# A change to a kernel

A Trainium2 kernel in raw Bass. Each change is traced through the code before it is run; then its result is given, and at the end why.

## The inputs

The reference program's inputs, by name, type and shape:

~~~text
x: float32 [1250, 768]
src: int32 [20000]
dst: int32 [20000]
edge_type_8: int32 [20000]
edge_weight: float32 [20000]
L0_gnn_W1: float32 [768, 2048]
L0_gnn_att_src1: float32 [4, 512]
L0_gnn_att_dst1: float32 [4, 512]
L0_gnn_b1: float32 [2048]
L0_gnn_W2: float32 [2048, 768]
L0_gnn_att_src2: float32 [1, 768]
L0_gnn_att_dst2: float32 [1, 768]
L0_gnn_b2: float32 [768]
L1_gnn_W1: float32 [8, 768, 768]
L1_gnn_root1: float32 [768, 768]
L1_gnn_b1: float32 [768]
L1_gnn_W2: float32 [8, 768, 768]
L1_gnn_root2: float32 [768, 768]
L1_gnn_b2: float32 [768]
L2_gnn_Wd: float32 [768, 24]
L2_gnn_bd: float32 [24]
L2_gnn_Wu: float32 [24, 768]
L2_gnn_bu: float32 [768]
L2_gnn_W1: float32 [768, 256]
L2_gnn_b1: float32 [256]
L2_gnn_W2: float32 [256, 768]
L2_gnn_b2: float32 [768]
L3_gnn_W: float32 [64, 64]
L3_gnn_attn_l: float32 [1, 12, 64]
L3_gnn_attn_r: float32 [1, 12, 64]
L3_gnn_W_res: float32 [64, 64]
~~~

## The kernel

This version passes the check below. Parts that the changes do not touch are left out, as marked.

~~~python
from contextlib import ExitStack
import concourse.bass as bass
from concourse import mybir
F32 = mybir.dt.float32
F32R = mybir.dt.float32r
BF16 = mybir.dt.bfloat16
F16 = mybir.dt.float16
I32 = mybir.dt.int32
ALU = mybir.AluOpType
ACT = mybir.ActivationFunctionType
AX_X = mybir.AxisListType.X
P = 125
# ... lines 13 to 16 left out
    def mark(self, ins):
        ins.then_inc(self.done, 1)
        self.k += 1
# ... lines 20 to 25 left out
        self.before = self.base + self.k
# ... lines 27 to 30 left out
def build(nc, a, out):
    N, D = a["x"].shape
    E, = a["src"].shape
    NT = N // P
    KD = D // 128
# ... lines 36 to 81 left out
    with ExitStack() as ctx:
# ... lines 83 to 88 left out
        bank = [ctx.enter_context(nc.psum_tensor(f"bank{i}", [128, 512], F32)) for i in range(8)]
# ... lines 90 to 123 left out
        def placed(name, at, *shape, dt=F32R):
# ... lines 125 to 135 left out
            return v.rearrange(f"p ({' '.join(names)}) -> p {' '.join(names)}", **dict(zip(names, shape)))
# ... lines 137 to 174 left out
        H_AT = [node, 2 * node]
        H_HI = 2 * node + NT * C0
        HT_AT = node + NT * C0 + 2 * C0
        SCORE_AT = H_HI + NT * C0
# ... lines 179 to 188 left out
        S_ROW = W2_SET[1] + 2 * W2C
# ... lines 190 to 196 left out
        def cut(at, *shape, dt=F32, parts=128):
# ... lines 198 to 206 left out
            if len(shape) > 1:
                v = v.rearrange(f"p ({' '.join(names)}) -> p {' '.join(names)}", **dict(zip(names, shape)))
            return v
        node_a = cut(0, NT, D, parts=P)
        node_b = cut(node, NT, D, parts=P)
        xT = cut(2 * node, KD, N)
        rest = fixed
        mask = cut(rest, NT, N, parts=P)
# ... lines 215 to 279 left out
        h_raw = [cut(o, NT, C0, parts=P) for o in H_AT]
# ... lines 281 to 286 left out
        mask_slot = [cut(S_ROW + N, N, parts=P), cut(SCORE_AT + 2 * N, N, parts=P)]
# ... lines 288 to 297 left out
        al3 = cut(rest + NT * N + node, 2, NT, H3, parts=P)
        at = rest + NT * N + node + 2 * NT * H3
        att3 = cut(at, KD, 2, 2)
        logit3 = cut(at + 4 * KD, KD, 2, 2)
# ... lines 302 to 335 left out
        mask_d = dram("mask_d", [N, N])
        own_mask_d = dram("own_mask_d", [N, N])
        h_d = dram("h_d", [H0, N, C0])
# ... lines 339 to 368 left out
        w3_cleared, w3_loaded, w3_turned, w3T_ready = sem("w3_cleared"), sem("w3_loaded"), sem("w3_turned"), sem("w3T_ready")
# ... lines 370 to 372 left out
        mask_stored, mask_loaded = [sem(f"mask_stored{i}") for i in range(2)], sem("mask_loaded")
# ... lines 374 to 379 left out
        bulk_loaded = sem("bulk_loaded")
# ... lines 381 to 387 left out
        group_taken, acc_loaded, acc_ready, x_saved = sem("group_taken"), sem("acc_loaded"), sem("acc_ready"), [sem(f"x_saved{i}") for i in range(2)]
        edge_ready, keys_ready, above_ready = sem("edge_ready"), sem("keys_ready"), sem("above_ready")
        sums_made, sums_taken, bins_ready = sem("sums_made"), sem("sums_taken"), sem("bins_ready")
        held_made, held_taken, first_ready = sem("held_made"), sem("held_taken"), sem("first_ready")
        rank_made, rank_taken = sem("rank_made"), sem("rank_taken")
        order_filled, order_placed, order_loaded = sem("order_filled"), sem("order_placed"), sem("order_loaded")
        pool_done = sem("pool_done")
        own_stored = [sem("own_stored_first"), sem("own_stored_rest")]
        weight_high, weight_low = sem("weight_high"), sem("weight_low")
        h_stored = [sem(f"h_stored{i}") for i in range(4)]
        h_loaded, feature_high, feature_low = sem("h_loaded"), sem("feature_high"), sem("feature_low")
        al_done, al_turned, al_ready = sem("al_done"), sem("al_turned"), sem("al_ready")
        mask_in, score_high, hT_high = [sem(f"mask_in{i}") for i in range(2)], sem("score_high"), sem("hT_high")
        dense_high, dense_low = sem("dense_high"), sem("dense_low")
        mm_made, mm_taken = sem("mm_made"), sem("mm_taken")
        sqrt_in, sqrt_done = sem("sqrt_in"), sem("sqrt_done")
# ... lines 404 to 409 stand in the diff
        def next_phase(eng):
            n = phases[eng] = phases.get(eng, 0) + 1
            eng.drain().then_inc(phase_end, 1)
            eng.wait_ge(phase_end, 5 * n)
        def arrive(eng):
            phases[eng] = phases.get(eng, 0) + 1
            eng.drain().then_inc(phase_end, 1)
        def unit(u):
            return u + 1 + PRE
        def piece(u, c):
            return 3 * u + c + 1 + 3 * PRE
        counts = {}
        def tick(name, by=1):
            counts[name] = counts.get(name, 0) + by
            return counts[name]
# ... lines 425 to 451 left out
        def dve_scale(dve, chain, t, to, tiles):
# ... lines 453 to 455 left out
            for d in tiles:
                dve.tensor_scalar(to[:, d], t[:, d], moments[:, d, 0:1], rstd[:, d:d + 1], op0=ALU.subtract, op1=ALU.mult).then_inc(ln_done, 1)
# ... lines 458 to 466 left out
        def dve_x_low(dve, c, k):
            dve.wait_ge(dense_high, c * KD + k + 1)
            dve.tensor_tensor(x0_lo[k][:, X_CUTS[c]], x0_raw[:, k, X_CUTS[c]], x0_hi[k][:, X_CUTS[c]].bitcast(F32), op=ALU.subtract).then_inc(dense_low, 1)
        def act_w1_high(act, h, k):
            act.wait_ge(w_in_loaded, 16 * (h + 1))
            if h >= 2:
                act.wait_ge(h_made, unit((h - 1) * NT - 1))
            act.copy(w1_hi[h % 2][:, k], w1_raw[h % 2][:, k]).then_inc(weight_high, 1)
        def dve_w1_low(dve, h, k):
            dve.wait_ge(weight_high, h * KD + k + 1)
            dve.tensor_tensor(w1_lo[h % 2][:, k], w1_raw[h % 2][:, k], w1_hi[h % 2][:, k].bitcast(F32), op=ALU.subtract).then_inc(weight_low, 1)
        def act_w2_high(act, h, k):
            act.wait_ge(w_out_loaded, 16 * (KC0 * h + 1))
            act.copy(w2_hi[h % 2][:, k], w2_raw[h % 2][:, k]).then_inc(weight_high, 1)
        def dve_w2_low(dve, h, k):
            dve.wait_ge(weight_high, H0 * KD + h * KC0 + k + 1)
            dve.tensor_tensor(w2_lo[h % 2][:, k], w2_raw[h % 2][:, k], w2_hi[h % 2][:, k].bitcast(F32), op=ALU.subtract).then_inc(weight_low, 1)
        def act_h_high(act, h, t):
            act.wait_ge(h_loaded, 16 * (NT * h + 1))
            if h:
                act.wait_ge(agg_made, unit(h * NT - 1))
            act.copy(h_hi[t], h_raw[h % 2][:, t]).then_inc(feature_high, 1)
        def dve_h_low(dve, h, t):
            dve.wait_ge(feature_high, h * NT + t + 1)
            dve.tensor_tensor(h_lo[h % 2][t], h_raw[h % 2][:, t], h_hi[t].bitcast(F32), op=ALU.subtract).then_inc(feature_low, 1)
        def pe_row_turn(pe, h, to):
            pe.transpose(to, al_s[:, h * NT:(h + 1) * NT], ident[0:P, 0:P]).then_inc(al_turned, 1)
        def act_row_turn(act, h, at):
            act.wait_ge(al_turned, h + 1)
            act.activation(alT[:, h % 2, 0:P], at, ACT.Copy, scale=-1.0).then_inc(al_ready, 1)
        def pe_s_row(pe, h, b0):
            pe.wait_ge(al_ready, h + 1)
            for t in range(NT):
                pe.matmul(bank[b0 + t // 4][0:P, (t % 4) * P:(t % 4 + 1) * P], ident[0:NT, t:t + 1].to_broadcast([NT, P]), alT[:, h % 2, 0:P],
                          start=True, stop=True).then_inc(s_spread, 1)
        def act_s_row(act, h, b0):
            if h:
                act.wait_ge(score_masked, unit(h * NT - 1))
            for c in range(3):
                ins = act_spread(act, h * NT, c, b0, s_row, s_row_low)
            ins.then_inc(s_row_ready, 1)
        def act_take_high(act, u):
            act.wait_ge(agg_made, unit(u - 2))
            for c, (t0, nt) in enumerate(PARTS):
                act.wait_ge(score_turned, piece(u, c))
                act.copy(tsc_hi[:, u % 2, t0:t0 + nt], bank[c][0:P, 0:nt * P].rearrange("p (t n) -> p t n", n=P)).then_inc(score_high, 1)
        def dve_take_low(dve, u):
            for c, (t0, nt) in enumerate(PARTS):
                dve.wait_ge(score_high, 3 * u + c + 1)
                dve.tensor_tensor(tsc_lo[:, u % 2, t0:t0 + nt], bank[c][0:P, 0:nt * P].rearrange("p (t n) -> p t n", n=P),
                                  tsc_hi[:, u % 2, t0:t0 + nt].bitcast(F32), op=ALU.subtract).then_inc(turned_taken, 1)
        def dve_mask(dve, chain, u):
# ... lines 519 to 525 stand in the diff
                pe.wait_ge(turned_taken, piece(u, c))
                for t in range(t0, t0 + nt):
                    if u % NT == 0:
                        if u < H0 * NT:
                            pe.wait_ge(feature_low, u + t + 1)
                        else:
                            pe.wait_ge(dense_low, 2 * KD + t + 1)
                    for b, hi, lo in zip(banks, high(t), low_part(t)):
                        w = hi.shape[-1]
                        for i, (x, y) in enumerate(((tsc_hi, hi), (tsc_hi, lo), (tsc_lo, hi))):
                            ins = pe.matmul(bank[b][0:P, 0:w], x[:, u % 2, t], y, start=(t == 0 and i == 0), stop=(t == NT - 1 and i == 2))
            ins.then_inc(agg_made, 1)
        def pe_hidden_turn(pe, u):
            pe.wait_ge(hidden_ready, unit(u))
            pe.wait_ge(hT_ready, unit(u - 1))
            for k in range(KC0):
# ... lines 542 to 563 left out
        def act_wide_high(act, t):
            act.wait_ge(part_taken, unit((H0 - 1) * NT + t))
            act.copy(wide_hi[t], node_a[:, t]).then_inc(dense_high, 1)
# ... lines 567 to 581 left out
        def dve_part(dve, u):
            d = u % NT
            dve.wait_ge(part_made, unit(u))
            for g in range(2):
                v = node_a[:, d, g * HD:(g + 1) * HD]
# ... lines 587 to 591 left out
        def dve_unit_mask(dve, chain, u, lag, d, sc, mask_row, srow, srow_low, ald, between=None):
# ... lines 593 to 613 left out
        def pe_unit_sum(pe, u, tsc, banks, feats):
            pe.wait_ge(agg_taken, unit(u - 2))
            for c, (t0, nt) in enumerate(PARTS):
                pe.wait_ge(turned_taken, piece(u, c))
                for t in range(t0, t0 + nt):
                    for b, f in zip(banks, feats(t)):
# ... lines 620 to 708 left out
        def make_tile(dve, k, before, free, dst, w, hi, lo):
# ... lines 710 to 713 left out
            dve.scalar_tensor_tensor(lo, gathered[:, k], w, hi.bitcast(F32), op0=ALU.mult, op1=ALU.subtract).then_inc(tile_ready, 1)
# ... lines 715 to 718 left out
        def add_group(dve, bank_at, d, taken, used):
# ... lines 720 to 722 left out
            for h in range(2):
                v = node_b[:, bass.ds(d, 1), h * HD:(h + 1) * HD].rearrange("p o c -> p (o c)")
# ... lines 725 to 760 left out
        def pe_tile(pe, k, at, hi, lo, first, last):
            for i, rows in enumerate((hi, lo)):
# ... lines 763 to 797 left out
                with pe.Fori(runs[d], runs[d + 1]) as j:
                    for k in range(GT):
                        pe.wait_ge(tile_ready, (j + past) * GT + (HB * GT + k + 1))
                        pe_tile(pe, k, SUM_BANKS[d % 3], hi_slot[k], lo_slot[k], False, False)
                for h in range(2):
                    ins = pe.matmul(bank[SUM_BANKS[d % 3] + h][0:P, 0:HD], zeros[0:1, 0:P], zeros[0:1, 0:HD], start=False, stop=True)
                ins.then_inc(sum_made, 1)
                if d + 2 < NT:
                    if d:
                        pe.wait_ge(sum_taken, c * NT + d)
                    for h in range(2):
                        pe_root_half(pe, d + 2, h)
                between(d)
        block = ctx.enter_context(nc.Block())
        @block.sync
# ... lines 813 to 825 stand in the diff
                sp.dma_start(w1_raw[h % 2], W1[:, :, h * C0:(h + 1) * C0]).then_inc(w_in_loaded, 16)
            def load_att(h):
                for i, v in enumerate((a["L0_gnn_att_src1"], a["L0_gnn_att_dst1"])):
                    sp.dma_start(att_rows[h % 2][:, i], spread(v[h, :], P)).then_inc(att_loaded, 16)
            def load_b1(h):
                sp.dma_start(b1_row, spread(a["L0_gnn_b1"][h * C0:(h + 1) * C0], P)).then_inc(b1_loaded, 16)
# ... lines 832 to 842 stand in the diff
                sp.wait_ge(weight_taken, 12 * (d + 1))
                sp.dma_start(wadj_d[d], wt[:, d % 2].rearrange("p s c -> p (s c)")).then_inc(wadj_stored[d % 2], 16)
            sp.wait_ge(inv_ready, 1)
            for i in range(4):
                w = min(WIN, P - WIN * i)
                sp.dma_start(inv_d.rearrange("(d n r) o -> n d (r o)", n=P, r=R)[WIN * i:WIN * i + w],
                             inv_count[0:w].rearrange("p (d i) r -> p d i r", i=4)[:, :, i]).then_inc(inv_stored, 16)
            for i in range(2):
                sp.wait_ge(wadj_stored[i], 16 * NT // 2)
            load_w1(1)
            next_phase(sp)
            load_att(1)
            for q in range(H0 * NT):
                h, n = divmod(q, NT)
                sp.wait_ge(h_ready, q + 1)
# ... lines 858 to 918 left out
            for d in range(NT):
                sp.wait_ge(ln_done, d + 1)
                sp.dma_start(x_d[d * P:(d + 1) * P, :], node_b[:, d]).then_inc(x_saved[d % 2], 16)
# ... lines 922 to 929 left out
            next_phase(sp)
            for v, t in ((wd, a["L2_gnn_Wd"].rearrange("(k p) c -> p k c", p=128)), (wu, a["L2_gnn_Wu"]),
                         (bd_col, a["L2_gnn_bd"].rearrange("(p o) -> p o", o=1)), (bu_row, spread(a["L2_gnn_bu"], P)),
                         (gw1, a["L2_gnn_W1"].rearrange("(k p) c -> p k c", p=128)), (gb1_row, spread(a["L2_gnn_b1"], P))):
                sp.dma_start(v, t).then_inc(bulk_loaded, 16)
            sp.dma_start(wadj.rearrange("p d s c -> p d (s c)"), wadj_d.rearrange("d p c -> p d c")).then_inc(wadj_loaded, 16)
            next_phase(sp)
            sp.dma_start(gw2, a["L2_gnn_W2"].rearrange("(k p) c -> p k c", p=128)).then_inc(bulk_loaded, 16)
            sp.dma_start(gb2_row, spread(a["L2_gnn_b2"], P)).then_inc(bulk_loaded, 16)
            sp.wait_ge(w3_cleared, 2)
            for i, v in enumerate((a["L3_gnn_attn_l"], a["L3_gnn_attn_r"])):
                for q in range(2):
                    sp.dma_start(att3[q * C3:(q + 1) * C3, :, i, q], v[0].rearrange("(k q) c -> q c k", q=2)[q],
                                 allow_slow_non_contiguous=True).then_inc(w3_loaded, 16)
            for i, w in enumerate((a["L3_gnn_W"], a["L3_gnn_W_res"])):
# ... lines 945 to 958 stand in the diff
            pool.memset(ones[:], 1.0).then_inc(consts, 1)
            pool.memset(zeros[:], 0.0).then_inc(consts, 1)
            pool.memset(minus_one[:], -1.0).then_inc(consts, 1)
            pool.memset(far[:], ABSENT).then_inc(consts, 1)
            pool.memset(tri, 0.0).then_inc(consts, 1)
            pool.iota(starts.rearrange("p (d i) -> p d i", i=4), pattern=[[P, NT + 1], [WIN, 4]], base=0, channel_multiplier=0,
                      allow_small_or_imprecise_dtypes=True).then_inc(consts, 1)
            pool.wait_ge(consts, 7)
            pool.tensor_copy(bounds[:, 0, 0:NW], starts[:, 0:NW]).then_inc(consts, 1)
            pool.tensor_copy(bounds[:, 1, 0:NW], starts[:, 1:NW + 1]).then_inc(consts, 1)
            pool.affine_select(out=ident[:], in_=ident[:], compare_op=ALU.not_equal, fill=1.0, base=0,
                               pattern=[[-1, 128]], channel_multiplier=1).then_inc(consts, 1)
            pool.affine_select(out=tri[:, 0:NW], in_=tri[:, 0:NW], compare_op=ALU.is_ge, fill=1.0, base=-1,
                               pattern=[[-1, NW]], channel_multiplier=1).then_inc(consts, 1)
            pool.iota(iota_row[:], pattern=[[1, N + 4]], base=0, channel_multiplier=0, allow_small_or_imprecise_dtypes=True).then_inc(consts, 1)
# ... lines 974 to 1024 left out
            for d in range(NT):
                pool.wait_ge(ln_taken, d + 1)
                pool.dma_start(mask_d[d * P:(d + 1) * P, :], mask[:, d]).then_inc(mask_stored[d % 2], 16)
                for e in range(max(d - 1, 0), NT if d == NT - 1 else d):
                    pool.wait_ge(own_ready, e + 1)
                    pool.dma_start(own_mask_d[e * P:(e + 1) * P, :], mask[:, e]).then_inc(own_stored[0 if e < 7 else 1], 16)
# ... lines 1031 to 1059 left out
            pool.memset(node_a, 0.0).then_inc(acc_cleared, 1)
# ... lines 1061 to 1101 left out
            for c in range(2):
                b = a[f"L1_gnn_b{c + 1}"]
                if c:
# ... lines 1105 to 1107 left out
                    pool.dma_start(node_b, x_d.rearrange("(n p) d -> p n d", p=P)).then_inc(acc_loaded, 16)
                if c == 0:
                    runs = tile_runs(mybir.EngineType.Pool)
                    for i in range(2):
                        pool.wait_ge(x_saved[i], 16 * NT // 2)
                    pool.wait_ge(row_turned, 2 * NT)
                    pool.wait_ge(order_loaded, 16)
                    for d in range(NT):
                        pool.dma_start(node_b[:, d], spread(b, P)).then_inc(acc_loaded, 16)
# ... lines 1117 to 1132 left out
        def _(act):
# ... lines 1134 to 1137 left out
            def act_logs(d):
# ... lines 1139 to 1141 left out
                act.activation(ln_row, mask[:, d], ACT.Relu, bias=minus_one[0:P, 0:1]).then_inc(ln_shifted, 1)
# ... lines 1143 to 1145 left out
                act.activation(mask[:, d], mask[:, d], ACT.Relu, scale=-ABSENT, bias=far[0:P, 0:1]).then_inc(far_marked, 1)
# ... lines 1147 to 1150 left out
            for w in range(NW + 3):
# ... lines 1152 to 1164 left out
                if w >= 4 and i < 3:
                    t0, nt = PARTS[i]
                    act.wait_ge(tile_turned, 3 * (d - 1) + i + 1)
                    act.copy(mask[:, d - 1, t0 * P:(t0 + nt) * P], bank[6][0:P, 0:nt * P]).then_inc(tile_taken, 1)
# ... lines 1169 to 1191 left out
            for q in range(H0 * NT):
# ... lines 1193 to 1199 left out
                act.dma_start(h_d[h][n * P:(n + 1) * P, :], h_stage[:, q % 4]).then_inc(h_stored[q % 4], 16)
# ... lines 1201 to 1220 left out
            def load_next(h, s):
# ... lines 1222 to 1227 left out
                if 2 <= s < 2 + NT // 2:
                    for t in (2 * s - 4, 2 * s - 3):
                        act.dma_start(h_raw[h % 2][:, t], h_d[h][t * P:(t + 1) * P, :]).then_inc(h_loaded, 16)
# ... lines 1231 to 1294 left out
            for c in range(2):
# ... lines 1296 to 1332 left out
                        for p in range(2 * (q - LAG) + HR if q >= LAG else 0, min(2 * (q - LAG) + HR + 2, 2 * HIDE)):
                            hidden_act(act, p, past)
                if c == 0:
                    act.wait_ge(w_ready, unit(R * 2))
                    act.dma_start(w_raw[:, 0], half_of(a["L1_gnn_W2"][0], 0)).then_inc(raw_loaded[0], 16)
                def turn_high(e):
                    for b, (k, nk) in enumerate(TURNS):
                        act.wait_ge(row_turned, 2 * NT + 2 * e + b + 1)
                        act.activation(xT_hi[:, k:k + nk, e * P:(e + 1) * P], bank[4 + b][:, 0:nk * P].rearrange("p (k n) -> p k n", k=nk), ACT.Relu).then_inc(turned_high, 1)
                def between_act(d):
                    if c == 0:
                        for e in range(max(d - 2, 0), NT if d == NT - 1 else d - 1):
                            turn_high(e)
                sum_act(act, c, runs, between_act)
                if c == 1:
# ... lines 1348 to 1354 stand in the diff
            act_turn(act, "turn_act", xT, KD)
            act.wait_ge(wadj_loaded, 16)
            for d in range(ADJ[0][1]):
                act.copy(adj_hi[d], wadj[:, d].rearrange("p t c -> p (t c)")).then_inc(dense_high, 1)
            for n in range(NT):
                act.wait_ge(mm_taken, NT + n + 1)
                act.copy(own_hi[0][:, n], xs[:, n]).then_inc(feature_high, 1)
            for d in range(ADJ[0][1], NT):
                act.copy(adj_hi[d], wadj[:, d].rearrange("p t c -> p (t c)")).then_inc(dense_high, 1)
            for d in range(NT):
                act.wait_ge(sum_taken, 2 * NT + d + 1)
                act.copy(own_hi[1][:, d], agg1[:, d]).then_inc(feature_high, 1)
            next_phase(act)
# ... lines 1368 to 1375 stand in the diff
            act.copy(w3T.rearrange("p a b -> p (a b)"), bank[6][:, 0:256]).then_inc(w3T_ready, 1)
            for n in range(NT):
                for g in range(3):
                    q = 3 * n + g
                    act.wait_ge(f_made, q + 1)
                    act.copy(res3[:, n, g * 256:(g + 1) * 256].rearrange("p (c f) -> p c f", c=2),
                             bank[q % 6][0:P, :].rearrange("p (c i f) -> p c i f", c=2, i=2)[:, :, 1]).then_inc(r_taken, 1)
            next_phase(act)
            for c in range(3):
                ins = act_spread(act, V3, c, 5, s_row3[:, 0], s_low3[:, 0])
            ins.then_inc(s_row_ready, 1)
            def act_3(u, k):
                if k + 2 >= 0:
                    act_unit_exp(act, u + (k + 2), k + 2, score3[:, (k + 2) % 4])
                if k + 1 >= 0:
# ... lines 1391 to 1393 left out
                    u = i * PAIR + V3
                    if k + 2 < PAIR or not last:
                        act_3(u, k)
                    elif k + 1 < PAIR:
                        act_unit_take(act, u + (k + 1), turned3[:, (k + 1) % 2])
                    if last and k == PAIR - 3:
                        act_sqrt(act, "sqrt_act", rstd[:, 0:ENDS])
                    q, d = k // NT + 1, k % NT
                    if 3 <= d < 6 and (q == 1 or not last):
                        ins = act_spread(act, u + q * NT, d - 3, 5, s_row3[:, q % 2], s_low3[:, q % 2])
                        if d == 5:
                            ins.then_inc(s_row_ready, 1)
            for k in (-2, -1):
                act_3(V3, k)
            with act.Fori(0, H3 // 2 - 1) as i:
# ... lines 1409 to 1417 stand in the diff
                pe.sem_inc(s, PRE)
            pe.sem_inc(score_turned, 3 * PRE)
            for s in hot_used:
                pe.sem_inc(s, 1)
            pe.wait_ge(consts, 12)
            for i in range(2):
                pe.matmul(bank[6][0:NB, i:i + 1], bounds[:, i], ones[0:1, 0:1], start=True, stop=True)
            pe.wait_ge(diag_ready, 1)
            for i in range(4):
                w = 128 if i % 2 == 0 else ROWS1
                o = 256 * (i // 2) + 128 * (i % 2)
                ins = pe.matmul(bank[7][0:NB, o:o + w], ones[:, 0:NB], diags[:, i, 0:w], start=True, stop=True)
            ins.then_inc(spans_spread, 1)
            pe.wait_ge(reach_ready, 1)
            pe.matmul(bank[6][0:1, 16:16 + NW], reach[:, 4:5], tri, start=True, stop=True)
            pe.matmul(bank[6][0:1, 80:80 + NB], reach[:, 2:3], ident[0:NB, 0:NB], start=True, stop=True).then_inc(table_made, 1)
            for i in range(4):
                pe.matmul(bank[i][:, 0:128], rows[:, i, 0, :], ident[:], start=True, stop=True)
# ... lines 1436 to 1442 stand in the diff
            for w in range(NW + 3):
                d, i = w // 4, w % 4
                if w < NW:
                    if i == 0:
                        first = end if w else 0
                        ends, shifts = window_runs(mybir.EngineType.PE, d)
                    else:
                        first = end
                    end, shift = ends[i], shifts[i]
                    acc = bank[3 * (w % 2):3 * (w % 2) + 3]
                    own = bank[7][:, w * FC:(w + 1) * FC]
                    if w >= 2:
                        pe.wait_ge(count_taken, 3 * (w - 1))
                        pe.wait_ge(weight_taken, 3 * (w - 1))
                    for b in acc:
# ... lines 1458 to 1575 left out
            def turn_first(e):
                pe.wait_ge(ln_done, e + 1)
# ... lines 1578 to 1581 left out
                for b, (k0, nk) in zip(FIRST_BANKS, TURNS):
                    for k in range(nk):
                        ins = pe.transpose(bank[b][:, k * P:(k + 1) * P], node_b[:, e, (k0 + k) * 128:(k0 + k + 1) * 128], ident[0:P, 0:P])
                    ins.then_inc(row_turned, 1)
            turn_first(0)
            for c in range(2):
# ... lines 1588 to 1620 left out
                    product(q % NT, q // NT % 2)
                    if 0 <= q - LAG < HIDE:
                        hidden_pe(pe, c, q - LAG, past, groups)
                def turn_row(e):
                    pe.wait_ge(sum_taken, e + 1)
                    pe.wait_ge(turned_low, 2 * NT + 2 * e)
                    for b, (k0, nk) in enumerate(TURNS):
                        for k in range(nk):
                            ins = pe.transpose(bank[4 + b][:, k * P:(k + 1) * P], node_b[:, e, (k0 + k) * 128:(k0 + k + 1) * 128], ident[0:P, 0:P])
                        ins.then_inc(row_turned, 1)
                def between_pe(d):
                    if c == 0:
                        for e in range(max(d - 1, 0), NT if d == NT - 1 else d):
                            turn_row(e)
                sum_pe(pe, c, runs, between_pe)
# ... lines 1636 to 1642 stand in the diff
                for k in range(KD):
                    ins = pe.matmul(bank[6][0:BOT, 0:nt * P], wd[:, k], xT[:, k, t0 * P:(t0 + nt) * P], start=(k == 0), stop=(k == KD - 1))
                ins.then_inc(t_made, 1)
            pe.wait_ge(t_taken, 3)
            for n in range(NT):
                if n >= 2:
                    pe.wait_ge(mm_taken, n - 1)
                for h in range(2):
                    ins = pe.matmul(bank[2 * (n % 2) + h][0:P, 0:HD], tT[:, n * P:(n + 1) * P], wu[:, h * HD:(h + 1) * HD], start=True, stop=True)
                ins.then_inc(mm_made, 1)
            pe.wait_ge(mm_taken, NT)
            pe_turn(pe, "turn_pe", node_a, KD)
            pe.wait_ge(piece_taken, counts["turn_pe"])
            for n in range(NT):
                if n >= 2:
                    pe.wait_ge(mm_taken, NT + n - 1)
                for k in range(KD):
                    ins = pe.matmul(bank[6 + n % 2][0:P, 0:G2], xT[:, k, n * P:(n + 1) * P], gw1[:, k], start=(k == 0), stop=(k == KD - 1))
                ins.then_inc(mm_made, 1)
            for c in range(2):
                for d in range(NT):
                    q = c * NT + d
                    if q >= 4:
                        pe.wait_ge(sum_taken, 2 * NT + q - 3)
                    if c == 0:
                        pe.wait_ge(dense_low, 2 * KD + NT + d + 1)
                    for t in range(NT):
                        if d == 0:
                            pe.wait_ge(feature_low, (H0 + c) * NT + t + 1)
                        v = slice(t * CT, t * CT + P)
                        for i, (w, own) in enumerate(((adj_hi[d], own_hi[c]), (adj_lo[d], own_hi[c]), (adj_hi[d], own_lo[c]))):
                            ins = pe.matmul(bank[q % 4][0:P, 0:G2], w[:, v], own[:, t], start=(t == 0 and i == 0), stop=(t == NT - 1 and i == 2))
                    ins.then_inc(sum_made, 1)
# ... lines 1676 to 1682 stand in the diff
                for h in range(2):
                    for k in range(KG2):
                        ins = pe.matmul(bank[2 * (n % 2) + h][0:P, 0:HD], zT[:, k, n * P:(n + 1) * P], gw2[:, k, h * HD:(h + 1) * HD],
                                        start=(k == 0), stop=(k == KG2 - 1))
                ins.then_inc(mm_made, 1)
            next_phase(pe)
            pe_turn(pe, "turn_pe", node_b, KD)
            pe.wait_ge(w3_loaded, 16 * 8)
            for i in range(2):
                pe.transpose(bank[6][:, i * 128:(i + 1) * 128], w3[:, i], ident[:])
            pe.matmul(bank[7][:, 0:4 * KD], w3[:, 0], att3.rearrange("p k i q -> p (k i q)"), start=True, stop=True).then_inc(w3_turned, 1)
# ... lines 1694 to 1711 stand in the diff
            for t in range(NT):
                pe_spread(pe, V3 + t, t, 5, s_diag3[:, t % 4])
            pe_unit_turn(pe, V3, score3[:, 0])
            def pe_pair(i, last):
                for k in range(PAIR):
                    u, q, d = i * PAIR + V3, k // NT, k % NT
                    if k + 1 < PAIR or not last:
                        pe_unit_turn(pe, u + (k + 1), score3[:, (k + 1) % 4])
                    h = i * 2 + q
                    pe_unit_sum(pe, u + k, turned3[:, k % 2], [3 + k % 2], lambda t: [node_a[:, t, bass.ds(h * C3, C3)]])
                    if d < NT // 2 and (q == 0 or not last):
                        if d == 0:
                            pe.wait_ge(s_row_ready, h + (H0 + 2))
                        for t in (2 * d, 2 * d + 1):
                            pe_spread(pe, u + ((q + 1) * NT + t), t, 5, s_diag3[:, ((q + 1) * NT + t) % 4])
# ... lines 1727 to 1730 left out
        def _(dve):
# ... lines 1732 to 1795 left out
            def count_own(d):
# ... lines 1797 to 1799 left out
                dve.tensor_tensor(own_far[:, d % 2], mask[:, d, d * P:(d + 1) * P], ident[0:P, 0:P], op=ALU.add).then_inc(own_counted, 1)
            def finish_own(d):
                dve.wait_ge(mask_stored[d % 2], 16 * (d // 2 + 1))
                dve.wait_ge(ln_out, 2 * (d + 1))
                dve.tensor_tensor(mask[:, d, d * P:(d + 1) * P], own_far[:, d % 2], own_ln[:, d % 2], op=ALU.subtract).then_inc(own_ready, 1)
            def take_log(d):
                dve.wait_ge(far_marked, d + 1)
                dve.tensor_tensor(mask[:, d], mask[:, d], ln_row, op=ALU.subtract).then_inc(ln_taken, 1)
# ... lines 1808 to 1897 left out
            def wide_low_part(t):
                dve.wait_ge(dense_high, 2 * KD + t + 1)
                dve.tensor_tensor(wide_lo[t], node_a[:, t], wide_hi[t].bitcast(F32), op=ALU.subtract).then_inc(dense_low, 1)
            def wide_logits(d):
# ... lines 1902 to 1904 left out
                for i, al in ((1, al_d), (0, al_s)):
                    chain(dve.tensor_tensor_reduce(out=wide_out, in0=node_a[:, d], in1=wide_rows[:, i], scale=1.0, scalar=0.0,
# ... lines 1907 to 1955 left out
            def leave_b(u, d):
                r = dve_unit_rden(dve, chain, u, u)
                for g in range(2):
                    v = slice(g * HD, (g + 1) * HD)
                    ins = dve.scalar_tensor_tensor(node_b[:, d, v], bank[3 + 2 * (u % 2) + g][0:P, 0:HD], r, b2_row[:, v], op0=ALU.mult, op1=ALU.add)
# ... lines 1961 to 1965 left out
            def add_x(d):
                dve.wait_ge(x_loaded[d % 2], 16 * (d // 2 + 1))
                dve.tensor_tensor(node_b[:, d], node_b[:, d], x_slot[:, d % 2], op=ALU.add).then_inc(x_used, 1)
                dve.wait_ge(x_used, d + 1)
                dve_stats(dve, chain, node_b, d)
# ... lines 1971 to 1979 left out
            for s in range(NT + 1):
# ... lines 1981 to 1984 left out
                if s == NT - 1:
                    dve_scale(dve, chain, node_b, node_b, range(NT - 2))
# ... lines 1987 to 2008 left out
            dve_scale(dve, chain, node_b, node_b, range(NT - 2, NT))
            for e in range(2, NT):
                first_low(e)
            for c in range(2):
# ... lines 2013 to 2026 left out
                else:
                    dve.wait_ge(bias_loaded, 16)
                    dve.wait_ge(acc_loaded, 16 * (NT + 1))
                    for d in range(NT):
                        chain.mark(dve.tensor_tensor(node_b[:, d], node_b[:, d], bias_row, op=ALU.add))
# ... lines 2032 to 2059 left out
                def take(d):
                    for g in range(2):
                        v = node_b[:, d, g * HD:(g + 1) * HD]
# ... lines 2063 to 2069 left out
                                                 op0=ALU.max, op1=ALU.subtract).then_inc(turned_low, 1)
                def between_dve(d):
                    if c == 0 and d >= 2:
                        turn_low(d - 2)
                    if c == 1 and d >= 1:
                        dve.wait_ge(sum_taken, NT + d)
                        dve_stats(dve, chain, node_b, d - 1)
                sum_dve(dve, c, runs, last_split, take, between_dve)
                if c == 0:
                    dve.wait_ge(root_made, NT)
                    split(R + 1, 0)
                    for e in (NT - 2, NT - 1):
                        turn_low(e)
                if c == 1:
                    dve.wait_ge(sum_taken, 2 * NT)
# ... lines 2085 to 2091 stand in the diff
                    v = slice(g * HD, (g + 1) * HD)
                    chain.mark(dve.tensor_tensor(node_a[:, n, v], bank[2 * (n % 2) + g][0:P, 0:HD], bu_row[:, v], op=ALU.add))
                chain.wait()
                dve.tensor_tensor(node_a[:, n], node_a[:, n], node_b[:, n], op=ALU.add).then_inc(mm_taken, 1)
            dve.wait_ge(dinv_loaded, 16)
            def adjacency_low(d):
                dve.wait_ge(dense_high, 2 * KD + NT + d + 1)
                dve.tensor_tensor(adj_lo[d], wadj[:, d].rearrange("p t c -> p (t c)"), adj_hi[d].bitcast(F32), op=ALU.subtract).then_inc(dense_low, 1)
            def row_low_part(c, n, own):
                dve.wait_ge(feature_high, (H0 + c) * NT + n + 1)
                dve.tensor_tensor(own_lo[c][:, n], own[:, n], own_hi[c][:, n].bitcast(F32), op=ALU.subtract).then_inc(feature_low, 1)
            for n in range(NT):
                dve.wait_ge(mm_made, NT + n + 1)
                dve.tensor_scalar(xs[:, n], bank[6 + n % 2][0:P, 0:G2], dinv[:, n:n + 1], None, op0=ALU.mult).then_inc(mm_taken, 1)
                if n < ADJ[0][1]:
# ... lines 2107 to 2109 left out
            row_low_part(0, NT - 1, xs)
            for d in range(ADJ[0][1], NT):
                adjacency_low(d)
            def with_own(v, c, d):
                dve.wait_ge(sum_made, (2 + c) * NT + d + 1)
                chain(dve.tensor_tensor(v, bank[(c * NT + d) % 4][0:P, 0:G2], own_hi[c][:, d].bitcast(F32), op=ALU.add))
                chain(dve.tensor_tensor(v, v, own_lo[c][:, d].bitcast(F32), op=ALU.add))
            for d in range(NT):
                with_own(agg1[:, d], 0, d)
                chain(dve.scalar_tensor_tensor(agg1[:, d], agg1[:, d], dinv[:, d:d + 1], gb1_row, op0=ALU.mult, op1=ALU.add))
                dve.tensor_scalar(agg1[:, d], agg1[:, d], 0.0, dinv[:, d:d + 1], op0=ALU.max, op1=ALU.mult).then_inc(sum_taken, 1)
                if d:
                    row_low_part(1, d - 1, agg1)
            row_low_part(1, NT - 1, agg1)
            for d in range(NT):
# ... lines 2125 to 2131 stand in the diff
                    v = slice(g * HD, (g + 1) * HD)
                    chain.mark(dve.tensor_tensor(node_a[:, n, v], bank[2 * (n % 2) + g][0:P, 0:HD], gb2_row[:, v], op=ALU.add))
                chain.wait()
                dve.tensor_tensor(node_b[:, n], node_b[:, n], node_a[:, n], op=ALU.add).then_inc(mm_taken, 1)
                dve.wait_ge(mm_taken, 2 * NT + n + 1)
# ... lines 2137 to 2146 stand in the diff
                    dve.wait_ge(f_made, q + 1)
# ... lines 2148 to 2155 stand in the diff
            def mask_3(v, m, h, between=None):
                d = m % NT
                if d == 0:
                    dve.wait_ge(s_row_ready, h + (H0 + 2))
                q = (m // NT) % 2
                dve_unit_mask(dve, chain, v, 4, m, score3[:, m % 4], mask[:, d], s_row3[:, q], s_low3[:, q],
                              al3[:, 1, d, bass.ds(h, 1)], between)
            def rden_3(v, k):
                dve.wait_ge(weight_made, unit(v))
                r = rden[:, k % 4:k % 4 + 1]
                chain.mark(dve.tensor_scalar(r, den[:, k % 4:k % 4 + 1], TINY, None, op0=ALU.max))
                return lambda: chain.mark(dve.reciprocal(r, r))
            for t in range(NT):
                diag_3(V3 + t, t, 0, t)
            mask_3(V3, 0, 0)
            mask_3(V3 + 1, 1, 0)
            mask_3(V3 + 2, 2, 0, lambda: rden_3(V3, 0))
            def dve_pair(i, last):
                for k in range(PAIR):
# ... lines 2175 to 2193 left out
                    if last and q:
                        dve.wait_ge(agg_taken, unit(u + k))
                        chain(dve.scalar_tensor_tensor(node_b[:, d], res3[:, d], 0.0, node_b[:, d], op0=ALU.max, op1=ALU.add))
                        dve_stats(dve, chain, node_b, d)
                        if d == ENDS - 1:
                            dve_moments(dve, chain, range(ENDS))
                        if d == ENDS:
                            dve_scale(dve, chain, node_b, node_b, range(ENDS))
# ... lines 2202 to 2207 left out
            dve_scale(dve, chain, node_b, node_b, range(ENDS, NT))
# ... lines 2209 to 2227 left out
~~~

## The check

Each version is built for the chip and then run in the instruction-level simulator with its race detector on. The run must end, and the outputs must be finite and agree with the reference within bounds. A version can fail by a data race, a semaphore race, a deadlock, NaN or inf, wrong values, a read of memory that it has not written, or a refusal by the build. The simulator fills memory that was never written with NaN and refuses most reads of bytes that still belong to an earlier tile.

## Change 1, to the kernel above

~~~diff
--- before.py
+++ after.py
@@ -404,6 +404,7 @@
         ln_done = sem("ln_done")
         def spread(v, n):
             return v.partition_broadcast(n)
+        ROWS = ((0, P - P % 15), (P - P % 15, P))
         def settle(eng):
             eng.sem_inc(gate, 1)
         phases = {}
@@ -519,7 +520,7 @@
             h, d = divmod(u, NT)
             if d == 0:
                 dve.wait_ge(s_row_ready, h + 1)
-            dve.wait_ge(mask_in[u % 2], 16 * (u // 2 + 1))
+            dve.wait_ge(mask_in[u % 2], 32 * (u // 2 + 1))
             dve_unit_mask(dve, chain, u, 2, u, score[:, u % 2], mask_slot[u % 2], s_row, s_row_low, al_d[:, u:u + 1])
         def pe_sum(pe, u, banks, high, low_part):
             for c, (t0, nt) in enumerate(PARTS):
@@ -813,13 +814,14 @@
         def _(sp):
             for s in y_stored:
                 sp.sem_inc(s, 16)
-            sp.dma_start(node_a, a["x"].rearrange("(n p) d -> p n d", p=P)).then_inc(bulk_loaded, 16)
             sp.wait_ge(rows_ready, 1)
             for i, v in enumerate([a["dst"], a["src"], a["edge_type_8"], a["edge_weight"]]):
                 to = raw[:, i] if i < 3 else rows[:, i]
                 sp.dma_start(to[0:128, 0, :], v[0:128 * 128].rearrange("(t e) -> t e", e=128)).then_inc(loaded, 16)
                 sp.dma_start(to[0:FULL - 128, 1, :], v[128 * 128:FULL * 128].rearrange("(t e) -> t e", e=128)).then_inc(loaded, 16)
                 sp.dma_start(to[FULL - 128:FULL - 127, 1, 0:TAIL], v[FULL * 128:E].rearrange("(t e) -> t e", e=TAIL)).then_inc(loaded, 16)
+            for lo, hi in ROWS:
+                sp.dma_start(node_a[lo:hi], a["x"].rearrange("(n p) d -> p n d", p=P)[lo:hi]).then_inc(bulk_loaded, 16)
             W1 = a["L0_gnn_W1"].rearrange("(k p) c -> p k c", p=128)
             W2 = a["L0_gnn_W2"].rearrange("(h k p) c -> h p k c", h=H0, p=128)
             def load_w1(h):
@@ -832,11 +834,13 @@
             def load_w2(h):
                 sp.dma_start(w2_raw[h % 2], W2[h]).then_inc(w_out_loaded, 16)
             def load_h(h):
-                sp.dma_start(h_raw[h % 2], h_d[h].rearrange("(n p) c -> p n c", p=P)).then_inc(h_loaded, 16)
+                for lo, hi in ROWS:
+                    sp.dma_start(h_raw[h % 2][lo:hi], h_d[h].rearrange("(n p) c -> p n c", p=P)[lo:hi]).then_inc(h_loaded, 16)
             def load_mask(u):
                 if u >= 2:
                     sp.wait_ge(score_masked, unit(u - 2))
-                sp.dma_start(mask_slot[u % 2], own_mask_d[u % NT * P:(u % NT + 1) * P, :]).then_inc(mask_in[u % 2], 16)
+                for lo, hi in ROWS:
+                    sp.dma_start(mask_slot[u % 2][lo:hi], own_mask_d[u % NT * P + lo:u % NT * P + hi, :]).then_inc(mask_in[u % 2], 16)
             load_w1(0)
             load_att(0)
             for d in range(NT):
@@ -945,14 +949,15 @@
                 for q in range(2):
                     sp.dma_start(w3[q * C3:(q + 1) * C3, i, q * C3:(q + 1) * C3], w).then_inc(w3_loaded, 16)
             next_phase(sp)
-            for d in range(0, NT, 2):
-                sp.dma_start(mask[:, d], mask_d[d * P:(d + 1) * P, :]).then_inc(mask_loaded, 16)
+            for lo, hi in ROWS:
+                sp.dma_start(mask[lo:hi], mask_d.rearrange("(n p) s -> p n s", p=P)[lo:hi]).then_inc(mask_loaded, 16)
             next_phase(sp)
             for d in range(NT):
                 sp.wait_ge(ln_done, 3 * NT + d + 1)
-                sp.dma_start(out[d * P:d * P + P // 2, :], node_b[0:P // 2, d]).then_inc(x_saved[0], 16)
-            for i in range(2):
-                sp.wait_ge(x_saved[i], 16 * NT // 2 + 16 * NT)
+                for (lo, hi), stored in zip(ROWS, x_saved):
+                    sp.dma_start(out[d * P + lo:d * P + hi, :], node_b[lo:hi, d]).then_inc(stored, 16)
+            for stored in x_saved:
+                sp.wait_ge(stored, 16 * NT // 2 + 16 * NT)
         @block.gpsimd
         def _(pool):
             pool.memset(ident[:], 0.0).then_inc(consts, 1)
@@ -1348,7 +1353,7 @@
                     act_sqrt(act, "sqrt_act", rstd[:])
             next_phase(act)
             act_turn(act, "turn_act", xT, KD)
-            act.wait_ge(bulk_loaded, 16 * 7)
+            act.wait_ge(bulk_loaded, 16 * 8)
             for c, (t0, nt) in enumerate(PARTS):
                 act.wait_ge(t_made, c + 1)
                 act.activation(tT[:, t0 * P:(t0 + nt) * P], bank[6][0:BOT, 0:nt * P], ACT.Relu, bias=bd_col).then_inc(t_taken, 1)
@@ -1368,8 +1373,6 @@
             act_turn(act, "turn_act", zT, KG2)
             act_sqrt(act, "sqrt_act", rstd[:])
             next_phase(act)
-            for d in range(1, NT, 2):
-                act.dma_start(mask[:, d], mask_d[d * P:(d + 1) * P, :]).then_inc(mask_loaded, 16)
             act_turn(act, "turn_act", xT, KD)
             act.wait_ge(w3_turned, 1)
             act.copy(logit3.rearrange("p k i q -> p (k i q)"), bank[7][:, 0:4 * KD]).then_inc(w3T_ready, 1)
@@ -1409,9 +1412,6 @@
                 act_pair(i, False)
             act_pair(H3 // 2 - 1, True)
             act_sqrt(act, "sqrt_act", rstd[:, ENDS:NT])
-            for d in range(NT):
-                act.wait_ge(ln_done, 3 * NT + d + 1)
-                act.dma_start(out[d * P + P // 2:(d + 1) * P, :], node_b[P // 2:P, d]).then_inc(x_saved[1], 16)
         @block.tensor
         def _(pe):
             for s in (s_spread, agg_made, h_made, part_made, prod_made, hidden_turned):
@@ -1436,7 +1436,7 @@
                 ins = pe.matmul(bank[i][:, 128:ET], rows[0:ROWS1, i, 1, :], ident[0:ROWS1, 0:ROWS1], start=True, stop=True)
             ins.then_inc(edges_turned, 1)
             pe.wait_ge(edges_taken, 1)
-            pe.wait_ge(bulk_loaded, 16)
+            pe.wait_ge(bulk_loaded, 16 * 2)
             pe_turn(pe, "turn_pe", node_a, KD)
             pe.wait_ge(piece_taken, counts["turn_pe"])
             pe.wait_ge(table_ready, 1)
@@ -1636,7 +1636,7 @@
             next_phase(pe)
             pe_turn(pe, "turn_pe", node_b, KD)
             pe.wait_ge(piece_taken, counts["turn_pe"])
-            pe.wait_ge(bulk_loaded, 16 * 7)
+            pe.wait_ge(bulk_loaded, 16 * 8)
             for c, (t0, nt) in enumerate(PARTS):
                 if c:
                     pe.wait_ge(t_taken, c)
@@ -1676,7 +1676,7 @@
             next_phase(pe)
             pe_turn(pe, "turn_pe", agg2, KG2)
             pe.wait_ge(piece_taken, counts["turn_pe"])
-            pe.wait_ge(bulk_loaded, 16 * 9)
+            pe.wait_ge(bulk_loaded, 16 * 10)
             for n in range(NT):
                 if n >= 2:
                     pe.wait_ge(mm_taken, 2 * NT + n - 1)
@@ -1694,18 +1694,16 @@
             pe.wait_ge(w3T_ready, 2)
             pe.wait_ge(piece_taken, counts["turn_pe"])
             for n in range(NT):
-                for k in range(KD):
-                    ins = pe.matmul(bank[7][0:P, 4 * (n * KD + k):4 * (n * KD + k + 1)], xT[:, k, n * P:(n + 1) * P],
-                                    logit3[:, k].rearrange("p i q -> p (i q)"), start=True, stop=True)
-            ins.then_inc(w3_turned, 1)
-            for n in range(NT):
                 for g in range(3):
                     q = 3 * n + g
                     if q >= 6:
                         pe.wait_ge(f_taken, q - 5)
                         pe.wait_ge(r_taken, q - 5)
                     for c in range(2):
-                        ins = pe.matmul(bank[q % 6][0:P, c * 256:(c + 1) * 256], xT[:, 2 * g + c, n * P:(n + 1) * P],
+                        k = 2 * g + c
+                        pe.matmul(bank[7][0:P, 4 * (n * KD + k):4 * (n * KD + k + 1)], xT[:, k, n * P:(n + 1) * P],
+                                  logit3[:, k].rearrange("p i q -> p (i q)"), start=True, stop=True)
+                        ins = pe.matmul(bank[q % 6][0:P, c * 256:(c + 1) * 256], xT[:, k, n * P:(n + 1) * P],
                                         w3T.rearrange("p a b -> p (a b)"), start=True, stop=True)
                     ins.then_inc(f_made, 1)
             next_phase(pe)
@@ -2085,7 +2083,7 @@
                     dve_stats(dve, chain, node_b, NT - 1)
                     dve_norm(dve, chain, node_b, node_b)
             next_phase(dve)
-            dve.wait_ge(bulk_loaded, 16 * 7)
+            dve.wait_ge(bulk_loaded, 16 * 8)
             for n in range(NT):
                 dve.wait_ge(mm_made, n + 1)
                 for g in range(2):
@@ -2125,7 +2123,7 @@
                 with_own(agg2[:, d], 1, d)
                 dve.tensor_scalar(agg2[:, d], agg2[:, d], dinv[:, d:d + 1], None, op0=ALU.mult).then_inc(sum_taken, 1)
             next_phase(dve)
-            dve.wait_ge(bulk_loaded, 16 * 9)
+            dve.wait_ge(bulk_loaded, 16 * 10)
             for n in range(NT):
                 dve.wait_ge(mm_made, 2 * NT + n + 1)
                 for g in range(2):
@@ -2137,10 +2135,6 @@
                 dve_stats(dve, chain, node_b, n)
             dve_norm(dve, chain, node_b, node_b)
             next_phase(dve)
-            dve.wait_ge(w3_turned, 2)
-            for i in range(2):
-                chain.mark(dve.tensor_copy(al3[:, i].rearrange("p n (k q) -> p n k q", q=2),
-                                           bank[7][0:P, 0:4 * KD * NT].rearrange("p (n k i q) -> p n k i q", n=NT, k=KD, i=2)[:, :, :, i]))
             for n in range(NT):
                 for g in range(3):
                     q = 3 * n + g
@@ -2148,8 +2142,11 @@
                     dve.wait_ge(r_taken, q + 1)
                     dve.tensor_copy(node_a[:, n, g * 256:(g + 1) * 256].rearrange("p (c f) -> p c f", c=2),
                                     bank[q % 6][0:P, :].rearrange("p (c i f) -> p c i f", c=2, i=2)[:, :, 0]).then_inc(f_taken, 1)
+            for i in range(2):
+                chain.mark(dve.tensor_copy(al3[:, i].rearrange("p n (k q) -> p n k q", q=2),
+                                           bank[7][0:P, 0:4 * KD * NT].rearrange("p (n k i q) -> p n k i q", n=NT, k=KD, i=2)[:, :, :, i]))
             next_phase(dve)
-            dve.wait_ge(mask_loaded, 16 * NT)
+            dve.wait_ge(mask_loaded, 32)
             chain(dve.tensor_scalar(al3[:, 1], al3[:, 1], SLOPE - 1.0, None, op0=ALU.mult))
             def diag_3(v, k, h, t):
                 dve_diag(dve, v, 4, s_diag3[:, k % 4], al3[:, 0, t, bass.ds(h, 1)])
~~~

### Trace

1. Hunks in order.
 - `ROWS` is new: P = 125, P % 15 = 5, so ((0,120),(120,125)).
 - `dve_mask` waits `mask_in[u % 2]` at 32 per trip instead of 16.
 - The SP load of `x` into `node_a` moves behind the edge loads and becomes two DMAs on `bulk_loaded`.
 - `load_h` becomes two DMAs on `h_loaded`, and `load_mask` two on `mask_in`.
 - The `mask` reload becomes two SP DMAs on `mask_loaded`. ACT's half of it goes, and DVE waits for 32.
 - The `out` stores become two SP DMAs per tile, one on each `x_saved`. ACT's stores go.
 - `bulk_loaded` waits become 32 (PE), 128 (ACT, PE, DVE) and 160 (PE, DVE).
 - PE's logit matmuls into bank 7 are folded into the feature loop, with their `w3_turned` increment gone.
 - DVE's `al3` copies move behind the `f_taken` loop, with the `w3_turned` wait for 2 gone.

2. `ROWS` slices. Rows 0..119 and 120..124 cover 0..124 with no overlap. Partition 120 as a start concerns DMAs only. By the DMA page of the Trainium skill, 120 rows give k = 15 and 5 rows give k = 5. Each DMA still adds 16 in all, since the sequencer writes the remainder. The shapes on both sides agree: `node_a[lo:hi]` is [rows, NT, D], and the rearranged DRAM view is sliced on p.

3. `mask_in`. For u = 0, `load_mask(0)` adds 16 + 16 on `mask_in[0]`, and DVE waits 32 * 1. For u = 2, the load first waits `score_masked` at unit(0). DVE masks u = 0 only after its 32, so nothing from u = 2 can fill the first count, and the second wait is 64. For u = 1 and u = 3 the same holds on `mask_in[1]`. Every printed wait is at the sum of all DMAs issued until then. This one balances.

4. `bulk_loaded`. `node_a` now gives 32. The six loads after a later phase bring 128, and `gw2` and `gb2_row` bring 160. PE's first wait is 32, then 128 and 160; ACT waits 128; DVE waits 128 and 160. At each wait the following group sits behind a `next_phase` that needs all five engines, so only complete groups are in play. Does the move block anything? SP now waits `rows_ready` before loading x, but it already waited there before the edge loads. PE needs `edges_taken` before `bulk_loaded`, so there is no circle in the printed lines. The counts agree.

5. `h_loaded`. The writer is now
 `for lo, hi in ROWS: sp.dma_start(h_raw[h % 2][lo:hi], ...).then_inc(h_loaded, 16)`,
 which adds 32 per call. The reader `act_h_high` is printed as unchanged context:
 `act.wait_ge(h_loaded, 16 * (NT * h + 1))`.
 For h = 0 this waits for 16. For h = 1 it waits for 16 * NT + 16.
 What did the old sum consist of? `load_next` on ACT adds 16 for each of NT tiles of a later head, giving NT * 16 per head, and the "+ 1" is one whole-head `load_h`. So head 0 comes through `load_h(0)`. The call itself is in left-out lines; the "+ 1" has no other printed source.
 The new total after `load_h(0)` is 32, yet the wait remains 16.

6. Can another condition make 16 enough? `act_h_high(act, 0, t)` goes straight from the wait to `act.copy(h_hi[t], h_raw[0][:, t])` over all 125 partitions. The `if h:` wait on `agg_made` does not apply at h = 0.
 The two DMAs are issued back to back on SP with no wait between. The DMA page says that completion is not FIFO per issuing engine, and that two in-flight DMAs on one semaphore can fill each other's count.
 Here the 120-row DMA uses k = 15, so its remainder of 1 is written at once. The 5-row one uses k = 5, so 11 is written at once. At issue the semaphore can stand at 12 with nothing landed, and four engine completions from either DMA reach 16.
 The wait for 16 can thus be met by different increments: all of the first DMA, all of the second, or a mixture. A drain on SP would not order DMA completions either. Nothing printed closes this.

7. Later heads. For h = 1 the available sum is 32 + 16 * NT and the wait is 16 * NT + 16, one DMA short. With t = 0..NT-1 loaded individually, the last tile's DMA may still be in flight. The shortage persists for h = 2 and beyond. It is never a hang, since the count is always over what is awaited.

8. The consequence of step 6 on memory: ACT reading `h_raw[0]` beside the second DMA's write is also a data race. The wait comes before the copy, so the ambiguity on the semaphore is met first.

9. `mask_loaded`: 2 * 16 = 32 and DVE waits 32. ACT's increments and loads leave together with the old 16 * NT. The two row ranges cover all NT tiles. This is exact.

10. `out` stores. Each tile d waits `ln_done` at 3 * NT + d + 1 before both DMAs. Each `x_saved` gets NT * 16 on top of the NT // 2 * 16 from the earlier stores, equal to the final waits `16 * NT // 2 + 16 * NT`. Pool's earlier wait at `16 * NT // 2` lies well before, in another phase.

11. Bank 7. PE writes columns 4 * (n * KD + k) onward, 4 wide, with start and stop on each. With k = 2 * g + c for g = 0..2 and c = 0..1, k runs 0..5, so the same columns are covered as before if KD = 6, as three groups of 256 suggest. ACT's read of bank 7 for `logit3` is before `w3T_ready` 2, which PE awaits. DVE reads bank 7 after `f_made` at 3 * NT. That increment is on the last feature matmul, and the TensorE page says matmuls complete in program order, so all logit matmuls are done. The remaining `w3_turned` wait is ACT's for 1, still incremented once. The `al3` marks are followed by `next_phase`, whose drain lets the engine go idle before the next use.

12. Weighing. Masks, bulk loads, output stores and bank 7 hold up. The fault is `h_loaded`: two unordered DMAs increment it by 32 while `act_h_high` still waits for 16 at head 0. That is a wait that different increments can meet, present on any schedule, with a data race on `h_raw[0]` right behind it. The forecast is a semaphore race reported at `act_h_high`, with a data race as the second possibility.

Verdict before the run: it fails with a semaphore race (chance of passing: 4 in 100).

### Result

The version failed with a semaphore race.

~~~text
SemaphoreRace: Activation (I-4024) waits for semaphore $239 h_loaded >= 16, which can be met by SP (I-155) (incremented it to 16) and also by SP (I-156) (incremented it to 32): on hardware the wait may pass after either.
~~~

## Trying a fix

Steps 5 and 6 found this: Activation's I-4024 is the head-0 wait of `act_h_high`, `h_loaded >= 16`, while I-155 and I-156 are the two DMAs of `load_h`, bringing 16, then 32. The wait must count both, at every head: `NT * h + 2` DMAs.

~~~diff
--- before.py
+++ after.py
@@ -484,5 +484,5 @@
             dve.tensor_tensor(w2_lo[h % 2][:, k], w2_raw[h % 2][:, k], w2_hi[h % 2][:, k].bitcast(F32), op=ALU.subtract).then_inc(weight_low, 1)
         def act_h_high(act, h, t):
-            act.wait_ge(h_loaded, 16 * (NT * h + 1))
+            act.wait_ge(h_loaded, 16 * (NT * h + 2))
             if h:
                 act.wait_ge(agg_made, unit(h * NT - 1))
~~~

Head 0 now waits for 32, all that `load_h(0)` adds; each later head adds NT single-tile DMAs, so `16 * (NT * h + 2)` is again the full sum. A second `load_h` call or another `h_loaded` wait in left-out lines would upset this, though the old "+ 1" makes a second call unlikely. The counts of `mask_in`, `bulk_loaded`, `mask_loaded` and `x_saved` agree in print. A fault hidden behind this early stop remains the main risk, so a pass is likely. Chance of passing: 85 in 100.

The patched version passed the check.

The pass bears out the new count at every head that the check ran; the patched version was not run on a chip. The patch cures the fault: Activation now waits for both pieces of `load_h`, and the change keeps its split loads. That `load_h` runs only once was inferred from the old `+ 1`, since the call stands in left-out lines. The patch gives up nothing of the change, and the printed code shows no other wait on `h_loaded` to mend.

## Why change 1 failed

The rule comes from the DMA page of the Trainium skill: DMAs in flight on one semaphore can fill each other's count, and completion is not FIFO per issuing engine, so only the full sum shows that all rows have landed. Before the change `load_h` was one DMA, and 16 was its full count. A chip could be harmed too, since ACT could copy rows not yet landed into `h_hi`; not run.

The trace in hindsight. Steps 5 and 6 decided it, and both hold.

Step 5 rested on a left-out call for `load_h(0)`, and step 7 on partly unseen `load_next` lines. The message bears out head 0; it does not name head 1, though the repaired formula covers the later heads and passed.

The patched version keeps the new counts on `mask_in`, `bulk_loaded`, `mask_loaded` and `x_saved` and the merged bank 7 loop, so its pass agrees with steps 3, 4, 9, 10 and 11. Step 8's data race was not reported; the full count removes it.

To carry over. When one DMA is split into several on the same semaphore, recount every wait on that semaphore, including those in helpers that the diff does not touch, and require the full sum of all pieces before the buffer is read.
